# A change to a kernel

A Trainium2 kernel in raw Bass. Each change is traced through the code before it is run; then its result is given, and at the end why.

## The inputs

From the reference program:

~~~python
kernel_name = 'mk_adaln_attn_ffn_d1_seqx_r8_ba4d8b'
~~~

The reference program's inputs, by name, type and shape:

~~~text
x: float32 [8, 128, 512]
itok_B_0_23: int32 [8]
itok_B_4_50: int32 [8]
L0_cond_W: float32 [512, 512]
L0_cond_b: float32 [512]
L0_cond_lora_As: float32 [32, 512, 16]
L0_cond_lora_Bs: float32 [32, 16, 512]
L0_attn_scales_q: float32 [4, 4096]
L0_attn_scales_k: float32 [4, 1024]
L0_attn_scales_v: float32 [4, 1024]
L0_attn_scales_o: float32 [32, 512]
L0_attn_qw_q: int32 [512, 4096]
L0_attn_qw_k: int32 [512, 1024]
L0_attn_qw_v: int32 [512, 1024]
L0_attn_qw_o: int32 [4096, 512]
L0_cond2_A: float32 [64, 512, 16]
L0_cond2_B: float32 [64, 16, 512]
L0_ffn_gamma: float32 [512]
L0_ffn_beta: float32 [512]
L0_ffn_w1: float32 [512, 512]
L0_ffn_b1: float32 [512]
L0_ffn_w3: float32 [512, 512]
L0_ffn_b3: float32 [512]
~~~

## The kernel

This version passes the check below. Parts that the changes do not touch are left out, as marked.

~~~python
import concourse.bass as bass
from concourse import mybir
from contextlib import ExitStack
import numpy as np
F32 = mybir.dt.float32
F32R = mybir.dt.float32r
BF16 = mybir.dt.bfloat16
I32 = mybir.dt.int32
ALU = mybir.AluOpType
ACT = mybir.ActivationFunctionType
AX = mybir.AxisListType
P = 128
B = 8
D = 512
T = B * P
C = D // P
NH, NKV = 32, 8
REP = NH // NKV
R = 16
HALF = T // 2
HB = B // 2
ZERO = 8.0
SCALE = float(1.0 / np.sqrt(np.float32(P)))
MASKED = -3.0e38
MAGIC = 12582912.0
QMAX = 127.0
EPS = 1e-5
TINY = 1e-8
K_ID, K_COS, K_SIN, K_TRI, K_ONE, K_BLK, K_END = 0, P, 2 * P, 3 * P, 4 * P, 5 * P, 5 * P + B
def shape_constants():
    t = np.zeros((P, K_END), np.float32)
    t[:, K_ID:K_ID + P] = np.eye(P, dtype=np.float32)
    inv = (np.float32(1.0) / np.power(np.float32(10000.0), np.arange(0, P, 2, dtype=np.float32) / np.float32(P)))
    ang = (np.arange(P, dtype=np.float32)[None, :] * inv.astype(np.float32)[:, None]).astype(np.float32)
    t[:, K_COS:K_COS + P] = np.concatenate([np.cos(ang), np.cos(ang)], 0)
    t[:, K_SIN:K_SIN + P] = np.concatenate([-np.sin(ang), np.sin(ang)], 0)
    t[:, K_TRI:K_TRI + P] = np.where(np.arange(P)[:, None] >= np.arange(P)[None, :], 0.0, MASKED)
    t[:, K_ONE:K_ONE + P] = 1.0
    t[:, K_BLK:K_BLK + B] = np.arange(P)[:, None] // R == np.arange(B)[None, :]
    return t
def build(nc, x, ids_a, ids_b, W, bias, lora_a, lora_b, sc_q, sc_k, sc_v, sc_o, qw_q, qw_k, qw_v, qw_o,
          low_a, low_b, gamma, beta, w1, b1, w3, b3, out):
    const_dram = nc.inline_tensor(shape_constants(), name="shape_constants").ap()
    ctx = ExitStack()
    with ctx:
        ctx.enter_context(nc.allow_non_contiguous_dma(reason="a bias of 512 values, one per partition"))
        def sb(name, shape, dt=F32):
            return ctx.enter_context(nc.sbuf_tensor(name, shape, dt))
        def sem(name):
            return ctx.enter_context(nc.semaphore(name))
        consts = sb("consts", [P, K_END])
        ident, ones = consts[:, K_ID:K_ID + P], consts[:, K_ONE:K_ONE + P]
        cos, sin = consts[:, K_COS:K_COS + P], consts[:, K_SIN:K_SIN + P]
        low_mask = consts[:, K_BLK:K_BLK + B]
        ident_b = sb("ident_b", [P, P], BF16)
# ... lines 56 to 72 left out
        raw_q = sb("raw_q", [P, 2, HALF])
        raw_kv = sb("raw_kv", [P, 2, HALF])
        swap_q = sb("swap_q", [P, 2, HALF])
        swap_k = sb("swap_k", [P, 2, HALF])
        rope_c = sb("rope_c", [P, 2, HALF])
        rope_s = sb("rope_s", [P, 2, HALF])
        probs = sb("probs", [P, 2, 2, HALF])
        probsT = sb("probsT", [P, 2, HALF])
# ... lines 81 to 95 left out
        WT = sb("WT", [P, C, D])
# ... lines 97 to 99 left out
        x_nat = [o_part[:, b // 3, b % 3, :] for b in range(6)] + [v_flat[:, 0:D], v_flat[:, D:2 * D]]
        W_nat = [raw_q[:, 0, :], raw_q[:, 1, :], raw_kv[:, 0, :], raw_kv[:, 1, :]]
        lA = qT[:, 0, 0:C * P].rearrange("p (c n) -> p c n", c=C)
        lB = qT[:, 0, C * P:C * P + D]
# ... lines 104 to 108 left out
        diag = probsT[:, :, :]
        sc_nat = rope_c[:, 0, :]
        so_nat = rope_c[0:NH, 1, :]
        low_h = kT[:, :]
        q_flat = qT[:, :, :].rearrange("p a (b i) -> p (a b) i", i=D)
        y_ln = [o_part[:, b // 3, b % 3, :] for b in range(6)] + [v_flat[:, 0:D], v_flat[:, D:2 * D]]
        resid = [q_flat[:, b, :] for b in range(4)] + [WT[:, b, :] for b in range(4)]
        y_tmp, y_h, y_g, y_out = raw_q, rope_c, rope_s, probsT
        y_q = w_q
        y_qT = sb("y_qT", [P, 2, 2, C, P], BF16)
# ... lines 119 to 126 left out
        banks = [ctx.enter_context(nc.psum_tensor(f"bank{n}", [P, HALF], F32)) for n in range(8)]
# ... lines 128 to 145 left out
        proj_done, first_group, groups_added = sem("proj_done"), sem("first_group"), sem("groups_added")
        swapped_q, swapped_k = sem("swapped_q"), sem("swapped_k")
        cos_done, sin_done, roped = sem("cos_done"), sem("sin_done"), sem("roped")
        wkv_made, wq_made, wo_made, scales_set = sem("wkv_made"), sem("wq_made"), sem("wo_made"), sem("scales_set")
        vT_done, v_kept = sem("vT_done"), sem("v_kept")
# ... lines 151 to 158 left out
        resT_done, res_kept = sem("resT_done"), sem("res_kept")
        affine_half, affine_done = sem("affine_half"), sem("affine_done")
        yq_made = [sem("y1q_made"), sem("y2q_made")]
        yT_done = [sem("y1T_done"), sem("y2T_done")]
        yT_kept = [sem("y1T_kept"), sem("y2T_kept")]
        ff_done = [sem("ff1_done"), sem("ff2_done")]
        ff_scaled = [sem("ff1_scaled"), sem("ff2_scaled")]
        b1_added, gelu_done = sem("b1_added"), sem("gelu_done")
        res_half, out_made = sem("res_half"), sem("out_made")
        K, V = "k", "v"
        UNITS_0, UNITS_G, ROPES_0, ROPES_G = 8, 12, 6, 10
        def pairs_of_prologue():
            return [(K, 0, 0), (0, 2, 2), (1, 4, 4), (V, 6, None)]
        def pairs_of(g, h, last):
            u, r = UNITS_0 + UNITS_G * g, ROPES_0 + ROPES_G * g
            if last and h >= 2:
                return []
            pairs = {0: [(2, u, r)], 1: [(3, u + 2, r + 2), (K, u + 4, r + 6)],
                     2: [(0, u + 6, r + 4)], 3: [(1, u + 8, r + 8), (V, u + 10, None)]}[h]
            return pairs[:1] if last else pairs
        def over_groups(eng, body):
            body(0, True, False)
            with eng.Fori(1, NKV - 1) as g:
                body(g, False, False)
            body(NKV - 1, False, True)
        def wait(eng, s, n):
            if not isinstance(n, int) or n > 0:
                eng.wait_ge(s, n)
        half = [slice(0, HALF), slice(HALF, T)]
        def raw(kind):
            return raw_kv if kind in (K, V) else raw_q
        def ropes_before(kind, g):
            return ROPES_0 + ROPES_G * g + {2: -2, 3: 0, 0: 2, 1: 4, V: 6}[kind]
        def seq(b):
            return slice(b * P, (b + 1) * P)
        def per_seq(ap):
            return ap.rearrange("p (b n) -> p b n", b=HB)
        def on_each_seq(table):
            return table.unsqueeze(1).broadcast_to([P, HB, P])
        block = ctx.enter_context(nc.Block())
        @block.sync
        def _(sp):
            for b in range(B):
                ia = sp.value_load(ids_a[b:b + 1].unsqueeze(0), min_val=0, max_val=lora_a.shape[0] - 1)
                sp.dma_start(lA[:, :, b * R:(b + 1) * R],
                             lora_a[bass.ds(ia, 1), :, :].rearrange("a (c p) r -> p (a c) r", p=P)).then_inc(d_la, 16)
                sp.dma_start(lB[b * R:(b + 1) * R, :],
                             lora_b[bass.ds(ia, 1), :, :].rearrange("a r o -> (a r) o")).then_inc(d_la, 16)
            def load_kv(g):
                wait(sp, wkv_made, 2 * g)
                for j, w in enumerate((qw_k, qw_v)):
                    sp.dma_start(wkv_i[:, j, :, :], w[:, bass.ds(g * P, P)].rearrange("(c p) n -> p c n", p=P)).then_inc(d_wkv, 16)
            def load_q(g):
                wait(sp, wq_made, REP * g)
                sp.dma_start(wq_i[:, :, :], qw_q[:, bass.ds(g * REP * P, REP * P)].rearrange("(c p) n -> p c n", p=P)).then_inc(d_wq, 16)
            def load_output(g, h):
                m = REP * g + h
                wait(sp, wo_made, m - 1)
                sp.dma_start(wo_i[:, h % 2, :], qw_o[bass.ds(m * P, P), :]).then_inc(d_wo[h % 2], 16)
            load_kv(0)
            load_q(0)
            for b in range(B):
                ib = sp.value_load(ids_b[b:b + 1].unsqueeze(0), min_val=0, max_val=low_a.shape[0] - 1)
                sp.dma_start(nA[:, :, b * R:(b + 1) * R],
                             low_a[bass.ds(ib, 1), :, :].rearrange("a (c p) r -> p (a c) r", p=P)).then_inc(d_na, 16)
                sp.dma_start(nB[b * R:(b + 1) * R, :],
                             low_b[bass.ds(ib, 1), :, :].rearrange("a r i -> (a r) i")).then_inc(d_na, 16)
            for m, row in enumerate((gamma, beta, b1, b3)):
                sp.dma_start(rows[:, m, :], row.partition_broadcast(P)).then_inc(d_rows, 16)
            load_output(0, 0)
            load_output(0, 1)
            def swap(kind, u, before):
                into, done = (swap_k, swapped_k) if kind == K else (swap_q, swapped_q)
                if before is not None:
                    sp.wait_ge(sin_done, before + 2)
                sp.wait_ge(groups_added, 3 * (u + 2))
                for a, b in ((0, P // 2), (P // 2, 0)):
                    sp.dma_start(into[a:a + P // 2, :, :], raw(kind)[b:b + P // 2, :, :]).then_inc(done, 16)
            swap(K, 0, None)
            swap(0, 2, None)
            swap(1, 4, 2)
            load_kv(1)
            load_q(1)
            def body(g, first, last):
                for h in range(REP):
                    pairs = pairs_of(g, h, last)
                    for kind, u, _ in pairs:
                        if kind == K:
                            swap(K, u, 0 if first else ROPES_0 + ROPES_G * (g - 1) + 6)
                        elif kind != V:
                            swap(kind, u, ropes_before(kind, g))
                    if h < 2 or not last:
                        load_output(g + h // 2, (h + 2) % REP)
                    if not last and not isinstance(g, int) or first:
                        if h == 1:
                            load_kv(g + 2)
                        if h == 3:
                            load_q(g + 2)
            body(0, True, False)
            with sp.Fori(1, NKV - 2) as g:
                body(g, False, False)
            body(NKV - 2, False, False)
            body(NKV - 1, False, True)
            for b in range(B):
                sp.wait_ge(out_made, b + 1)
                sp.dma_start(out[b, :, :], y_out[:, b % 2, :]).then_inc(d_out[b % 2], 16)
            for s in d_out:
                sp.wait_ge(s, 16 * (B // 2))
        @block.gpsimd
        def _(pool):
            def set_kv_scales(g):
                for j in range(2):
                    pool.tensor_copy(sc_now[:, REP + j:REP + j + 1, :],
                                     sc_cols[:, bass.ds(NH + NKV * j + g, 1), :]).then_inc(scales_set, 1)
            def set_q_scales(g):
                pool.tensor_copy(sc_now[:, 0:REP, :], sc_cols[:, bass.ds(g * REP, REP), :]).then_inc(scales_set, 1)
            def rope_adds(kind, r, target, free):
                for f in range(2):
                    pool.wait_ge(cos_done, r + f + 1)
                    pool.wait_ge(sin_done, r + f + 1)
                    free(f)
                    pool.tensor_tensor(target[:, half[f]], rope_c[:, f, :], rope_s[:, f, :], ALU.add).then_inc(roped, 1)
            def normalise(n, par, f):
                pool.wait_ge(inv_done, 2 * n + f + 1)
                pr = per_seq(probs[:, par, f, :])
                pool.tensor_tensor(pr, pr, rowinv[:, f, :].unsqueeze(2).broadcast_to([P, HB, P]), ALU.mult).then_inc(probs_done, 1)
            def add_output(n, f):
                unit = 2 * (n - 1) + f
                for c in range(C - 1):
                    pool.wait_ge(o_scaled, 3 * unit + c + 1)
                    wait(pool, o_added, 3 * (unit - 2) + c + 1)
                    a = accT[:, c, half[f]]
                    pool.tensor_tensor(a, a, o_part[:, f, c, :], ALU.add).then_inc(o_added, 1)
            def set_output_scales(n, h):
                wait(pool, o_scaled, 6 * (n - 1))
                wait(pool, o_direct, 2 * (n - 1))
                pool.tensor_copy(so_now[:, h % 2:h % 2 + 1, :], so_cols[:, bass.ds(n, 1), :]).then_inc(so_set, 1)
            pool.wait_ge(scT_kept, 4)
            set_kv_scales(0)
            set_q_scales(0)
            rope_adds(K, 0, kT, lambda f: pool.wait_ge(lin_done, 2 * C))
            rope_adds(0, 2, qT[:, 0, :], lambda f: pool.wait_ge(lin_done, 2 * C))
            rope_adds(1, 4, qT[:, 1, :], lambda f: pool.wait_ge(lowT_done, 2))
            for f in range(2):
                normalise(0, 0, f)
            def body(g, first, last):
                for h in range(REP):
                    n = REP * g + h
                    pairs = pairs_of(g, h, last)
                    ahead = not (last and h == 3)
                    if ahead:
                        normalise(n + 1, (h + 1) % 2, 0)
                    if pairs:
                        kind, u, r = pairs[0]
                        rope_adds(kind, r, qT[:, kind % 2, :], lambda f: pool.wait_ge(scores_done, 2 * n + f + 1))
                    done = UNITS_0 + UNITS_G * g
                    if h == 0 and not last:
                        pool.wait_ge(groups_added, 3 * done)
                        pool.wait_ge(first_group, done)
                        set_kv_scales(g + 1)
                    if h == 1 and not last:
                        pool.wait_ge(groups_added, 3 * (done + 4))
                        pool.wait_ge(first_group, done + 4)
                        set_q_scales(g + 1)
                    if h == 2 and not last:
                        rope_adds(K, r + 2, kT, lambda f: pool.wait_ge(scores_done, 2 * (n + 1) + f + 1))
                    if not (first and h == 0):
                        add_output(n, 0)
                    if ahead:
                        normalise(n + 1, (h + 1) % 2, 1)
                    if not (first and h == 0):
                        add_output(n, 1)
                    set_output_scales(n, h)
            over_groups(pool, body)
            for f in range(2):
                add_output(NH, f)
            pool.wait_ge(d_rows, 64)
            for i in range(B + 4):
                if i < B:
                    pool.wait_ge(ln_done, i + 1)
                    pool.tensor_tensor(y_ln[i], y_ln[i], rows[:, 0, :], ALU.mult).then_inc(affine_half, 1)
                    pool.wait_ge(affine_half, i + 1)
                    pool.tensor_tensor(y_ln[i], y_ln[i], rows[:, 1, :], ALU.add).then_inc(affine_done, 1)
                if 2 <= i < B + 2:
                    b = i - 2
                    pool.wait_ge(ff_scaled[0], b + 1)
                    pool.tensor_tensor(y_h[:, b % 2, :], y_h[:, b % 2, :], rows[:, 2, :], ALU.add).then_inc(b1_added, 1)
                if i >= 4:
                    b = i - 4
                    pool.wait_ge(res_kept, b + 1)
                    if b == 0:
                        pool.wait_ge(ffrow_kept, 2)
                    pool.tensor_tensor(resid[b], resid[b], rows[:, 3, :], ALU.add).then_inc(res_half, 1)
                    pool.wait_ge(res_half, b + 1)
                    pool.wait_ge(ff_scaled[1], b + 1)
                    if b >= 2:
                        pool.wait_ge(d_out[b % 2], 16 * (b // 2))
                    pool.tensor_tensor(y_out[:, b % 2, :], probs[:, 0, b % 2, :], resid[b], ALU.add).then_inc(out_made, 1)
        @block.scalar
        def _(act):
# ... lines 359 to 371 left out
            def load_ff(k):
                m, c = ff_w[k]
                act.dma_start(w_nat[:, k % 2, :], (w1, w3)[m][seq(c), :]).then_inc(d_ff[k % 2], 16)
# ... lines 375 to 383 left out
            for k in range(2 * C):
                c, f = k // 2, k % 2
                act.wait_ge(lin_done, k + 1)
                act.activation(h_hi[:, c, half[f]], banks[k % 4][:, :], ACT.Identity, bias=bias_col[:, c:c + 1]).then_inc(hi_made, 1)
                m, oc = ff_w[k]
                act.wait_ge(ffT_done, k + 1)
# ... lines 390 to 401 left out
            def dequant(dst, src, made):
                act.activation(dst, src, ACT.Copy, bias=-ZERO).then_inc(made, 1)
            def dequant_kv(g, j):
                act.wait_ge(d_wkv, 32 * g + 32)
                dequant(wkv[:, j, :, :], wkv_i[:, j, :, :], wkv_made)
            def dequant_q(g, slot):
                act.wait_ge(d_wq, 16 * g + 16)
                dequant(wq[:, slot, :, :], wq_i[:, :, slot * P:(slot + 1) * P], wq_made)
            def scale_of(kind):
                return {K: REP, V: REP + 1}.get(kind, kind)
            def first(kind, u, f, free):
                free(f)
                act.wait_ge(proj_done, 4 * (u + f) + 1)
                act.activation(raw(kind)[:, f, :], proj_bank[0][:, :], ACT.Copy,
                               scale=sc_now[:, scale_of(kind), 0:1]).then_inc(first_group, 1)
            def after_rope(r):
                def free(f):
                    act.wait_ge(cos_done, r + f + 1)
                    act.wait_ge(sin_done, r + f + 1)
                return free
            def after_v(turned):
                return lambda f: act.wait_ge(vT_done, turned + f + 1)
            def exps(n, par, f):
                act.wait_ge(negmax_done, 2 * n + f + 1)
                for b in range(HB):
                    e = act.activation(probs[:, par, f, seq(b)], score_bank[f][:, seq(b)], ACT.Exp,
                                       bias=negmax[:, f, b:b + 1], scale=SCALE, accum_out=rowsum[:, par, f, b:b + 1])
                e.then_inc(exp_done, 1)
            def keep_values(turned):
                for f in range(2):
                    act.wait_ge(vT_done, turned + f + 1)
                    act.activation(v_now[:, HB * f:HB * f + HB, :], per_seq(flow_bank[f][:, :]), ACT.Copy).then_inc(v_kept, 1)
            def keep_context(n, h, f):
                act.wait_ge(pv_done, 2 * n + f + 1)
                wait(act, o_done, 8 * (n - 2) + 4 * f + 4)
                act.activation(ctx_hi[:, h % 2, half[f]], flow_bank[f][:, :], ACT.Copy).then_inc(ctx_kept, 1)
            def scale_output(n, h, f):
                unit = 2 * (n - 1) + f
                act.wait_ge(so_set, n)
                for c in range(C - 1):
                    act.wait_ge(o_done, 4 * unit + c + 1)
                    wait(act, o_added, 3 * (unit - 2) + c + 1)
                    act.activation(o_part[:, f, c, :], proj_bank[c][:, :], ACT.Copy,
                                   scale=so_now[:, (h - 1) % 2, c:c + 1]).then_inc(o_scaled, 1)
            dequant_kv(0, 0)
            dequant_q(0, 0)
            dequant_kv(0, 1)
            for slot in range(1, REP):
                dequant_q(0, slot)
            act.wait_ge(scales_set, 3)
            nothing = lambda f: None
            for (kind, u, r), free in zip(pairs_of_prologue(), (nothing, nothing, after_rope(2), after_rope(0))):
                for f in range(2):
                    first(kind, u, f, free)
            for f in range(2):
                exps(0, 0, f)
            def body(g, first_body, last):
                for h in range(REP):
                    n = REP * g + h
                    pairs = pairs_of(g, h, last)
                    def project(pair, f):
                        kind, u, r = pair
                        if kind == K:
                            act.wait_ge(scales_set, 3 * (g + 1) + 2)
                        if kind == 0:
                            act.wait_ge(scales_set, 3 * (g + 2))
                        first(kind, u, f, after_v(2 * g) if kind == K else after_rope(ropes_before(kind, g)))
                    after_first = not (first_body and h == 0)
                    ahead = not (last and h == 3)
                    def keep_turned(f):
                        act.wait_ge(probsT_done, 2 * n + f + 1)
                        act.activation(probsT[:, f, :], flow_bank[f][:, :], ACT.Copy).then_inc(probsT_kept, 1)
                    if pairs:
                        project(pairs[0], 0)
                    act.wait_ge(d_wo[h % 2], 16 * (2 * g + h // 2 + 1))
                    wait(act, o_done, 8 * (n - 1))
                    dequant(wo[:, h % 2, :], wo_i[:, h % 2, :], wo_made)
                    if not last:
                        used = 4 * (UNITS_0 + UNITS_G * g)
                        if h == 0:
                            act.wait_ge(proj_done, used)
                            dequant_kv(g + 1, 0)
                            dequant_q(g + 1, 0)
                        if h == 1:
                            dequant_kv(g + 1, 1)
                            dequant_q(g + 1, 1)
                        if h == 2:
                            act.wait_ge(proj_done, used + 8)
                            dequant_q(g + 1, 2)
                        if h == 3:
                            act.wait_ge(proj_done, used + 16)
                            dequant_q(g + 1, 3)
                    if h == 0:
                        keep_values(2 * g)
                    keep_turned(0)
                    if pairs:
                        project(pairs[0], 1)
                    if ahead:
                        exps(n + 1, (h + 1) % 2, 0)
                    if after_first:
                        scale_output(n, h, 0)
                    keep_turned(1)
                    if after_first:
                        scale_output(n, h, 1)
                    for pair in pairs[1:]:
                        project(pair, 0)
                    if ahead:
                        exps(n + 1, (h + 1) % 2, 1)
                    keep_context(n, h, 0)
                    for pair in pairs[1:]:
                        project(pair, 1)
                    keep_context(n, h, 1)
            over_groups(act, body)
# ... lines 515 to 521 left out
            def keep_yT(m, b):
                act.wait_ge(yT_done[m], b + 1)
                act.activation(y_qT[:, m, b % 2, :, :],
                               banks[4 * m + b % 2][:, 0:C * P // 2].bitcast(BF16).rearrange("p (c n) -> p c n", c=C),
                               ACT.Copy).then_inc(yT_kept[m], 1)
# ... lines 527 to 538 left out
        def _(dve):
            own = [0]
            def link(ins):
                own[0] += 1
                ins.then_inc(dve_own, 1)
                dve.wait_ge(dve_own, own[0])
            dve.wait_ge(d_const, 16)
            dve.tensor_scalar(lora_mask[:, :], low_mask, 2.0, None, ALU.mult).then_inc(mask_made, 1)
            dve.tensor_copy(ident_b[:, :], ident).then_inc(consts_made, 1)
            dve.tensor_copy(tri_b[:, :], consts[:, K_TRI:K_TRI + P]).then_inc(consts_made, 1)
            dve.wait_ge(mask_made, 1)
            def quantise(src, top, scale, inv, tmp, dst, made):
                link(dve.tensor_reduce(top, src, AX.X, ALU.max, apply_absolute_value=True))
                link(dve.tensor_scalar(scale, top, 1.0 / QMAX, TINY, ALU.mult, ALU.max))
                link(dve.reciprocal(inv, scale))
                link(dve.tensor_scalar(tmp, src, inv, MAGIC, ALU.mult, ALU.add))
                link(dve.tensor_scalar(tmp, tmp, MAGIC + QMAX, MAGIC - QMAX, ALU.min, ALU.max))
                dve.tensor_scalar(dst, tmp, MAGIC, None, ALU.subtract).then_inc(made, 1)
            def quantise_weights(k):
                m, c = k // C, k % C
                dve.wait_ge(d_ff[k % 2], 16 * (k // 2) + 16)
                if k >= 2:
                    dve.wait_ge(ffT_done, k - 1)
                s = ff_scale[:, m, c:c + 1]
                quantise(w_nat[:, k % 2, :], ff_inv[:, m, c:c + 1], s, ff_inv[:, m, c:c + 1], w_tmp[:, k % 2, :],
                         w_q[:, k % 2, :], ffq_made)
                dve.tensor_scalar(diag[:, m, seq(c)], ident, s, None, ALU.mult).then_inc(diag_made, 1)
            for b in range(1, B, 2):
                dve.wait_ge(xT_done, b + 1)
# ... lines 568 to 579 left out
            for f in range(2):
                dve.wait_ge(u_done, f + 1)
                dve.tensor_tensor(per_seq(uT[:, half[f]]), per_seq(banks[5 + f][:, :]),
                                  lora_mask[:, HB * f:HB * f + HB].unsqueeze(2).broadcast_to([P, HB, P]),
                                  ALU.mult).then_inc(u_kept, 1)
            quantise_weights(0)
            for k in range(2 * C):
# ... lines 587 to 589 left out
                dve.wait_ge(hi_made, k + 1)
                dve.scalar_tensor_tensor(out=h_lo[:, c, half[f]], in0=banks[k % 4][:, :], scalar=bias_col[:, c:c + 1],
                                         in1=h_hi[:, c, half[f]], op0=ALU.add, op1=ALU.subtract).then_inc(lo_made, 1)
            def scale_of(kind):
                return {K: REP, V: REP + 1}.get(kind, kind)
            def add_groups(kind, u, f):
                into = raw(kind)[:, f, :]
                dve.wait_ge(first_group, u + f + 1)
                for j in range(1, C):
                    dve.wait_ge(proj_done, 4 * (u + f) + j + 1)
                    if j > 1:
                        dve.wait_ge(groups_added, 3 * (u + f) + j - 1)
                    dve.scalar_tensor_tensor(out=into, in0=proj_bank[j][:, :],
                                             scalar=sc_now[:, scale_of(kind), j:j + 1], in1=into,
                                             op0=ALU.mult, op1=ALU.add).then_inc(groups_added, 1)
            def rope_cos(kind, u, r, f):
                dve.wait_ge(groups_added, 3 * (u + f) + 3)
                wait(dve, roped, r + f - 1)
                dve.tensor_tensor(per_seq(rope_c[:, f, :]), per_seq(raw(kind)[:, f, :]), on_each_seq(cos), ALU.mult).then_inc(cos_done, 1)
            def rope_sin(kind, r, f, pair):
                swap, swapped = (swap_k, swapped_k) if kind == K else (swap_q, swapped_q)
                dve.wait_ge(swapped, 32 * pair + 32)
                wait(dve, roped, r + f - 1)
                dve.tensor_tensor(per_seq(rope_s[:, f, :]), per_seq(swap[:, f, :]), on_each_seq(sin), ALU.mult).then_inc(sin_done, 1)
            def rope(kind, u, r, pair):
                for f in range(2):
                    rope_cos(kind, u, r, f)
                for f in range(2):
                    rope_sin(kind, r, f, pair)
            def maxima(n, f):
                dve.wait_ge(scores_done, 2 * n + f + 1)
                dve.tensor_reduce(rowmax[:, f, :], per_seq(score_bank[f][:, :]), AX.X, ALU.max).then_inc(max_found, 1)
                dve.wait_ge(max_found, 2 * n + f + 1)
                dve.tensor_scalar(negmax[:, f, :], rowmax[:, f, :], -SCALE, None, ALU.mult).then_inc(negmax_done, 1)
            def inverse(n, par, f):
                dve.wait_ge(exp_done, 2 * n + f + 1)
                wait(dve, probs_done, 2 * (n - 1) + f + 1)
                dve.reciprocal(rowinv[:, f, :], rowsum[:, par, f, :]).then_inc(inv_done, 1)
            def split_context(n, h, f):
                dve.wait_ge(ctx_kept, 2 * n + f + 1)
                dve.tensor_tensor(ctx_lo[:, h % 2, half[f]], flow_bank[f][:, :], ctx_hi[:, h % 2, half[f]],
                                  ALU.subtract).then_inc(ctx_split, 1)
            def add_output(n, h, f):
                unit, c = 2 * (n - 1) + f, C - 1
                dve.wait_ge(so_set, n)
                dve.wait_ge(o_done, 4 * unit + C)
                wait(dve, o_direct, unit - 1)
                a = accT[:, c, half[f]]
                dve.scalar_tensor_tensor(out=a, in0=proj_bank[c][:, :], scalar=so_now[:, (h - 1) % 2, c:c + 1],
                                         in1=a, op0=ALU.mult, op1=ALU.add).then_inc(o_direct, 1)
            dve.wait_ge(scales_set, 3)
            for kind, u, r in pairs_of_prologue():
                for f in range(2):
                    add_groups(kind, u, f)
                if kind != V:
                    rope(kind, u, r, kind if kind != K else 0)
            for f in range(2):
                maxima(0, f)
            for f in range(2):
                inverse(0, 0, f)
            def body(g, first_body, last):
                for h in range(REP):
                    n = REP * g + h
                    pairs = pairs_of(g, h, last)
                    def add_first(f):
                        if pairs:
                            kind, u, r = pairs[0]
                            if kind == 0:
                                dve.wait_ge(scales_set, 3 * (g + 2))
                            add_groups(kind, u, f)
                    def add_second(f):
                        for kind, u, _ in pairs[1:]:
                            if kind == K:
                                dve.wait_ge(scales_set, 3 * (g + 1) + 2)
                            add_groups(kind, u, f)
                    def maxima_ahead(f):
                        if not (last and h == 3):
                            maxima(n + 1, f)
                    def inverse_ahead(f):
                        if not (last and h == 3):
                            inverse(n + 1, (h + 1) % 2, f)
                    def cos_part(f):
                        if pairs:
                            rope_cos(*pairs[0], f)
                    def sin_part(f):
                        if pairs:
                            rope_sin(pairs[0][0], pairs[0][2], f, n + 2)
                    def output_part(f):
                        if not (first_body and h == 0):
                            add_output(n, h, f)
                    add_first(0)
                    maxima_ahead(0)
                    add_first(1)
                    maxima_ahead(1)
                    cos_part(0)
                    inverse_ahead(0)
                    output_part(0)
                    cos_part(1)
                    sin_part(0)
                    output_part(1)
                    sin_part(1)
                    if h == 2 and not last:
                        u, r = UNITS_0 + UNITS_G * g + 4, ROPES_0 + ROPES_G * g + 6
                        rope(K, u, r, g + 1)
                    add_second(0)
                    inverse_ahead(1)
                    add_second(1)
                    for f in range(2):
                        split_context(n, h, f)
# ... lines 699 to 702 left out
            for f in range(2):
                dve.wait_ge(lowh_done, f + 1)
                dve.tensor_tensor(per_seq(low_h[:, half[f]]), per_seq(flow_bank[f][:, :]),
                                  low_mask[:, HB * f:HB * f + HB].unsqueeze(2).broadcast_to([P, HB, P]),
                                  ALU.mult).then_inc(lowh_kept, 1)
            for b in range(B):
                dve.wait_ge(low_done, b + 1)
# ... lines 710 to 712 left out
            for b in range(B):
                ins = dve.bn_aggr(moments[:, b, :], stats[:, b, :])
                if b == B - 1:
                    link(ins)
            link(dve.tensor_scalar(var[:, :], moments[:, :, 1], EPS, None, ALU.add))
            dve.tensor_scalar(rstd[:, 2, :], var[:, :], 0.5, None, ALU.mult).then_inc(var_done, 1)
            dve.wait_ge(std_done, 1)
            link(dve.reciprocal(rstd[:, 0, :], std[:, :]))
            link(dve.tensor_tensor(rstd[:, 1, :], rstd[:, 0, :], rstd[:, 0, :], ALU.mult))
            link(dve.tensor_tensor(rstd[:, 1, :], rstd[:, 1, :], rstd[:, 2, :], ALU.mult))
            link(dve.tensor_scalar(rstd[:, 1, :], rstd[:, 1, :], -1.0, 1.5, ALU.mult, ALU.add))
            link(dve.tensor_tensor(rstd[:, 0, :], rstd[:, 0, :], rstd[:, 1, :], ALU.mult))
            for b in range(B):
                dve.tensor_scalar(y_ln[b], banks[b][:, :], moments[:, b, 0:1], rstd[:, 0, b:b + 1],
                                  ALU.subtract, ALU.mult).then_inc(ln_done, 1)
            def quantise_rows(m, b, src):
                if b >= 2 or m == 1:
                    pass
                quantise(src, y_max[:, m, b:b + 1], y_scale[:, m, b:b + 1], y_inv[:, m, b:b + 1], y_tmp[:, m, :],
                         y_q[:, m, :], yq_made[m])
            for i in range(B + 4):
# ... lines 734 to 739 left out
                if 2 <= i < B + 2:
# ... lines 741 to 744 left out
                    dve.scalar_tensor_tensor(out=y_h[:, b % 2, :], in0=banks[2 + b % 2][:, :], scalar=y_scale[:, 0, b:b + 1],
                                             in1=ff_row[:, 0, :], op0=ALU.mult, op1=ALU.mult).then_inc(ff_scaled[0], 1)
                if 3 <= i < B + 3:
                    b = i - 3
# ... lines 749 to 752 left out
                if i >= 4:
# ... lines 754 to 757 left out
                    dve.scalar_tensor_tensor(out=probs[:, 0, b % 2, :], in0=banks[6 + b % 2][:, :], scalar=y_scale[:, 1, b:b + 1],
                                             in1=ff_row[:, 1, :], op0=ALU.mult, op1=ALU.mult).then_inc(ff_scaled[1], 1)
        @block.tensor
        def _(pe):
# ... lines 762 to 788 left out
            for f in range(2):
                for c in range(C):
                    mm = pe.matmul(banks[5 + f][:, :], lA[:, c, :], accT[:, c, half[f]], start=(c == 0), stop=(c == C - 1))
                mm.then_inc(u_done, 1)
            def turn_weights(k):
                pe.wait_ge(ffq_made, k + 1)
                if k == 0:
                    pe.wait_ge(scT_kept, 4)
                if k == 1:
                    pe.wait_ge(u_kept, 2)
                if k >= 2:
                    pe.wait_ge(ffT_kept, k - 1)
                for c in range(C):
                    mm = pe.transpose(banks[4 + k % 2][:, c * P // 2:(c + 1) * P // 2].bitcast(BF16), w_q[:, k % 2, seq(c)], ident_b[:, :])
                mm.then_inc(ffT_done, 1)
            pe.wait_ge(WT_act, 2)
            pe.wait_ge(WT_dve, 2)
            for k in range(2 * C):
# ... lines 807 to 811 left out
                pe.wait_ge(u_kept, f + 1)
                pe.matmul(banks[k % 4][:, :], lB[:, seq(o)], uT[:, half[f]], start=False, stop=True).then_inc(lin_done, 1)
                turn_weights(k)
            for m in range(2):
# ... lines 816 to 828 left out
            def wait_bank(j, m):
                if j < C - 1:
                    wait(pe, o_scaled, 3 * m + j + 1)
                else:
                    wait(pe, o_direct, m + 1)
            def project(kind, u, f, after=None):
                if f == 0:
                    weights(kind)
                for j in range(C):
                    if after is not None:
                        wait_bank(j, after)
                    if j == 0:
                        wait(pe, first_group, u + f)
                    else:
                        wait(pe, groups_added, 3 * (u + f - 1) + j)
                    w = {K: wkv[:, 0, j, :], V: wkv[:, 1, j, :]}.get(kind)
                    if w is None:
                        w = wq[:, kind, j, :]
                    pe.matmul(proj_bank[j][:, :], w, h_hi[:, j, half[f]], start=True, stop=False)
                    pe.matmul(proj_bank[j][:, :], w, h_lo[:, j, half[f]], start=False, stop=True).then_inc(proj_done, 1)
            def scores(n, par, f):
                wait(pe, exp_done, 2 * (n - 1) + f + 1)
                pe.matmul(score_bank[f][:, :], ident_b[:, :], on_each_seq(tri_b[:, :]), start=True, stop=False)
                for b in range(HB):
                    t = seq(HB * f + b)
                    mm = pe.matmul(score_bank[f][:, seq(b)], qT[:, par, t], kT[:, t], start=False, stop=(b == HB - 1))
                mm.then_inc(scores_done, 1)
            def turn_values(turned, u):
                for f in range(2):
                    pe.wait_ge(groups_added, 3 * (u + f) + 3)
                    for b in range(HB):
                        mm = pe.transpose(flow_bank[f][:, seq(b)], raw_kv[:, f, seq(b)], ident)
                    mm.then_inc(vT_done, 1)
            def output(n, h, f, after=None):
                unit = 2 * (n - 1) + f
                pe.wait_ge(ctx_split, unit + 1)
                pe.wait_ge(wo_made, n)
                for c in range(C):
# ... lines 867 to 873 left out
                    pe.matmul(proj_bank[c][:, :], w, ctx_hi[:, (h - 1) % 2, half[f]], start=True, stop=False)
                    pe.matmul(proj_bank[c][:, :], w, ctx_lo[:, (h - 1) % 2, half[f]], start=False, stop=True).then_inc(o_done, 1)
            made = {}
            def weights(kind):
                s, count = made[kind]
                pe.wait_ge(s, count)
            made.update({K: (wkv_made, 1), V: (wkv_made, 2), 0: (wq_made, 1), 1: (wq_made, 2)})
            for kind, u, r in pairs_of_prologue():
                for f in range(2):
                    project(kind, u, f)
            pe.wait_ge(roped, 4)
            for f in range(2):
                scores(0, 0, f)
            def body(g, first_body, last):
                for h in range(REP):
                    n = REP * g + h
                    pairs = pairs_of(g, h, last)
                    after_first = not (first_body and h == 0)
                    nxt = REP * (g + 1)
                    made.update({2: (wq_made, REP * g + 3), 3: (wq_made, REP * g + 4), K: (wkv_made, 2 * (g + 1) + 1),
                                 V: (wkv_made, 2 * (g + 1) + 2), 0: (wq_made, nxt + 1), 1: (wq_made, nxt + 2)})
                    def project_first(f):
                        if pairs:
                            project(*pairs[0][:2], f, after=2 * (n - 2) + 1)
                    def project_second(f):
                        for pair in pairs[1:]:
                            project(*pair[:2], f, after=2 * (n - 1) + 1)
                    def scores_ahead(f):
                        if last and h == 3:
                            return
                        at = ROPES_0 + ROPES_G * g
                        pe.wait_ge(roped, {0: at, 1: at + 2, 2: at + 4, 3: at + 8}[h])
                        scores(n + 1, (h + 1) % 2, f)
                    def turn_probs(f):
                        wait(pe, ctx_split, 2 * (n - 1) + f + 1)
                        pe.wait_ge(probs_done, 2 * n + f + 1)
                        if h == 0:
                            pe.wait_ge(v_kept, 2 * g + f + 1)
                        for b in range(HB):
                            mm = pe.transpose(flow_bank[f][:, seq(b)], probs[:, h % 2, f, seq(b)], ident)
                        mm.then_inc(probsT_done, 1)
                    def context(f):
                        pe.wait_ge(probsT_kept, 2 * n + f + 1)
                        for b in range(HB):
                            mm = pe.matmul(flow_bank[f][:, seq(b)], v_now[:, HB * f + b, :], probsT[:, f, seq(b)],
                                           start=(b == 0), stop=(b == HB - 1), skip_group_check=True)
                        mm.then_inc(pv_done, 1)
                    project_first(0)
                    scores_ahead(0)
                    if h == 0:
                        for f in range(2):
                            wait(pe, ctx_split, 2 * (n - 1) + f + 1)
                        turn_values(2 * g, UNITS_0 + UNITS_G * g - 2)
                    turn_probs(0)
                    project_first(1)
                    scores_ahead(1)
                    if after_first:
                        output(n, h, 0, after=pairs[0][1] + 1 if pairs else None)
                    turn_probs(1)
                    if after_first:
                        output(n, h, 1)
                    project_second(0)
                    context(0)
                    project_second(1)
                    context(1)
# ... lines 939 to 976 left out
_INS = ['x', 'itok_B_0_23', 'itok_B_4_50', 'L0_cond_W', 'L0_cond_b', 'L0_cond_lora_As', 'L0_cond_lora_Bs',
# ... lines 978 to 980 left out
def kernel(**inputs):
# ... lines 982 to 985 left out
    for name in _INS:
        a = np.ascontiguousarray(inputs[name])
        arrays[f"in_{name}"] = a
        args.append(nc.dram_tensor(f"in_{name}", a.shape, mybir.dt.from_np(a.dtype), kind="ExternalInput").ap())
    out = nc.dram_tensor("out", (B, P, D), F32, kind="ExternalOutput").ap()
# ... lines 991 to 994 left out
~~~

## The check

Each version is built for the chip and then run in the instruction-level simulator with its race detector on. The run must end, and the outputs must be finite and agree with the reference within bounds. A version can fail by a data race, a semaphore race, a deadlock, NaN or inf, wrong values, a read of memory that it has not written, or a refusal by the build. The simulator fills memory that was never written with NaN and refuses most reads of bytes that still belong to an earlier tile. The race detector takes semaphore waits and drains, with what follows from them, as order. Queue order serves between TensorE's matmuls and transposes, except in the row-tile case below; on another engine it does not order a compute instruction's write after an earlier compute instruction's read, whatever the distance. It also counts as data races, when nothing orders them, two engines on one PSUM bank and 32-partition quadrant, reads included; two matmuls from different row tiles of one tiling mode into one bank and quadrant; and two Pool instructions in which different Q7 cores both read or both write the same 16 partitions, the cores being counted from each operand's start partition. A wait on an engine's compute instruction covers its earlier compute instructions. Most reads of SBUF or PSUM bytes last written under another tensor's name are refused, padding included.

## Change 1, to the kernel above

~~~diff
--- before.py
+++ after.py
@@ -168,7 +168,7 @@
         K, V = "k", "v"
         UNITS_0, UNITS_G, ROPES_0, ROPES_G = 8, 12, 6, 10
         def pairs_of_prologue():
-            return [(K, 0, 0), (0, 2, 2), (1, 4, 4), (V, 6, None)]
+            return [(K, 0, 0), (0, 2, 2), (V, 4, None), (1, 6, 4)]
         def pairs_of(g, h, last):
             u, r = UNITS_0 + UNITS_G * g, ROPES_0 + ROPES_G * g
             if last and h >= 2:
@@ -187,6 +187,8 @@
         half = [slice(0, HALF), slice(HALF, T)]
         def raw(kind):
             return raw_kv if kind in (K, V) else raw_q
+        def rope_places(kind):
+            return (raw_kv, swap_k) if kind == K else (rope_c, rope_s)
         def ropes_before(kind, g):
             return ROPES_0 + ROPES_G * g + {2: -2, 3: 0, 0: 2, 1: 4, V: 6}[kind]
         def seq(b):
@@ -230,13 +232,13 @@
             def swap(kind, u, before):
                 into, done = (swap_k, swapped_k) if kind == K else (swap_q, swapped_q)
                 if before is not None:
-                    sp.wait_ge(sin_done, before + 2)
+                    sp.wait_ge(*before)
                 sp.wait_ge(groups_added, 3 * (u + 2))
                 for a, b in ((0, P // 2), (P // 2, 0)):
                     sp.dma_start(into[a:a + P // 2, :, :], raw(kind)[b:b + P // 2, :, :]).then_inc(done, 16)
             swap(K, 0, None)
             swap(0, 2, None)
-            swap(1, 4, 2)
+            swap(1, 6, (sin_done, 4))
             load_kv(1)
             load_q(1)
             def body(g, first, last):
@@ -244,9 +246,9 @@
                     pairs = pairs_of(g, h, last)
                     for kind, u, _ in pairs:
                         if kind == K:
-                            swap(K, u, 0 if first else ROPES_0 + ROPES_G * (g - 1) + 6)
+                            swap(K, u, (roped, 2 if first else ROPES_0 + ROPES_G * (g - 1) + 8))
                         elif kind != V:
-                            swap(kind, u, ropes_before(kind, g))
+                            swap(kind, u, (sin_done, ropes_before(kind, g) + 2))
                     if h < 2 or not last:
                         load_output(g + h // 2, (h + 2) % REP)
                     if not last and not isinstance(g, int) or first:
@@ -273,11 +275,12 @@
             def set_q_scales(g):
                 pool.tensor_copy(sc_now[:, 0:REP, :], sc_cols[:, bass.ds(g * REP, REP), :]).then_inc(scales_set, 1)
             def rope_adds(kind, r, target, free):
+                cos_part, sin_part = rope_places(kind)
                 for f in range(2):
                     pool.wait_ge(cos_done, r + f + 1)
                     pool.wait_ge(sin_done, r + f + 1)
                     free(f)
-                    pool.tensor_tensor(target[:, half[f]], rope_c[:, f, :], rope_s[:, f, :], ALU.add).then_inc(roped, 1)
+                    pool.tensor_tensor(target[:, half[f]], cos_part[:, f, :], sin_part[:, f, :], ALU.add).then_inc(roped, 1)
             def normalise(n, par, f):
                 pool.wait_ge(inv_done, 2 * n + f + 1)
                 pr = per_seq(probs[:, par, f, :])
@@ -311,6 +314,7 @@
                     if pairs:
                         kind, u, r = pairs[0]
                         rope_adds(kind, r, qT[:, kind % 2, :], lambda f: pool.wait_ge(scores_done, 2 * n + f + 1))
+                    set_output_scales(n, h)
                     done = UNITS_0 + UNITS_G * g
                     if h == 0 and not last:
                         pool.wait_ge(groups_added, 3 * done)
@@ -328,7 +332,6 @@
                         normalise(n + 1, (h + 1) % 2, 1)
                     if not (first and h == 0):
                         add_output(n, 1)
-                    set_output_scales(n, h)
             over_groups(pool, body)
             for f in range(2):
                 add_output(NH, f)
@@ -419,6 +422,8 @@
                     act.wait_ge(cos_done, r + f + 1)
                     act.wait_ge(sin_done, r + f + 1)
                 return free
+            def after_k(r):
+                return lambda f: act.wait_ge(roped, r + f + 1)
             def after_v(turned):
                 return lambda f: act.wait_ge(vT_done, turned + f + 1)
             def exps(n, par, f):
@@ -450,7 +455,7 @@
                 dequant_q(0, slot)
             act.wait_ge(scales_set, 3)
             nothing = lambda f: None
-            for (kind, u, r), free in zip(pairs_of_prologue(), (nothing, nothing, after_rope(2), after_rope(0))):
+            for (kind, u, r), free in zip(pairs_of_prologue(), (nothing, nothing, after_k(0), after_rope(2))):
                 for f in range(2):
                     first(kind, u, f, free)
             for f in range(2):
@@ -465,7 +470,8 @@
                             act.wait_ge(scales_set, 3 * (g + 1) + 2)
                         if kind == 0:
                             act.wait_ge(scales_set, 3 * (g + 2))
-                        first(kind, u, f, after_v(2 * g) if kind == K else after_rope(ropes_before(kind, g)))
+                        first(kind, u, f, after_v(2 * g) if kind == K else
+                              after_k(ropes_before(kind, g)) if kind == V else after_rope(ropes_before(kind, g)))
                     after_first = not (first_body and h == 0)
                     ahead = not (last and h == 3)
                     def keep_turned(f):
@@ -602,18 +608,22 @@
                     dve.scalar_tensor_tensor(out=into, in0=proj_bank[j][:, :],
                                              scalar=sc_now[:, scale_of(kind), j:j + 1], in1=into,
                                              op0=ALU.mult, op1=ALU.add).then_inc(groups_added, 1)
-            def rope_cos(kind, u, r, f):
+            def rope_cos(kind, u, r, f, pair):
                 dve.wait_ge(groups_added, 3 * (u + f) + 3)
-                wait(dve, roped, r + f - 1)
-                dve.tensor_tensor(per_seq(rope_c[:, f, :]), per_seq(raw(kind)[:, f, :]), on_each_seq(cos), ALU.mult).then_inc(cos_done, 1)
+                if kind == K:
+                    dve.wait_ge(swapped_k, 32 * pair + 32)
+                else:
+                    wait(dve, roped, r + f - 1)
+                dve.tensor_tensor(per_seq(rope_places(kind)[0][:, f, :]), per_seq(raw(kind)[:, f, :]), on_each_seq(cos), ALU.mult).then_inc(cos_done, 1)
             def rope_sin(kind, r, f, pair):
                 swap, swapped = (swap_k, swapped_k) if kind == K else (swap_q, swapped_q)
                 dve.wait_ge(swapped, 32 * pair + 32)
-                wait(dve, roped, r + f - 1)
-                dve.tensor_tensor(per_seq(rope_s[:, f, :]), per_seq(swap[:, f, :]), on_each_seq(sin), ALU.mult).then_inc(sin_done, 1)
+                if kind != K:
+                    wait(dve, roped, r + f - 1)
+                dve.tensor_tensor(per_seq(rope_places(kind)[1][:, f, :]), per_seq(swap[:, f, :]), on_each_seq(sin), ALU.mult).then_inc(sin_done, 1)
             def rope(kind, u, r, pair):
                 for f in range(2):
-                    rope_cos(kind, u, r, f)
+                    rope_cos(kind, u, r, f, pair)
                 for f in range(2):
                     rope_sin(kind, r, f, pair)
             def maxima(n, f):
@@ -638,11 +648,11 @@
                 dve.scalar_tensor_tensor(out=a, in0=proj_bank[c][:, :], scalar=so_now[:, (h - 1) % 2, c:c + 1],
                                          in1=a, op0=ALU.mult, op1=ALU.add).then_inc(o_direct, 1)
             dve.wait_ge(scales_set, 3)
-            for kind, u, r in pairs_of_prologue():
+            for (kind, u, r), turned in zip(pairs_of_prologue(), (None, (K, 0, 0, 0), (0, 2, 2, 0), (1, 6, 4, 1))):
                 for f in range(2):
                     add_groups(kind, u, f)
-                if kind != V:
-                    rope(kind, u, r, kind if kind != K else 0)
+                if turned:
+                    rope(*turned)
             for f in range(2):
                 maxima(0, f)
             for f in range(2):
@@ -670,7 +680,7 @@
                             inverse(n + 1, (h + 1) % 2, f)
                     def cos_part(f):
                         if pairs:
-                            rope_cos(*pairs[0], f)
+                            rope_cos(*pairs[0], f, n + 2)
                     def sin_part(f):
                         if pairs:
                             rope_sin(pairs[0][0], pairs[0][2], f, n + 2)
~~~

### Trace

1. Hunks in order.
- Prologue order becomes K u=0 r=0, 0 u=2 r=2, V u=4, 1 u=6 r=4.
- `rope_places` gives K `raw_kv` and `swap_k` in place of `rope_c` and `rope_s`.
- sync: `swap` takes a (semaphore, value) pair; K waits on `roped`, q kinds on `sin_done`.
- gpsimd: `rope_adds` reads the new places; `set_output_scales` moves ahead of the scale sets and of both `add_output` calls.
- scalar: `after_k` waits on `roped` before V overwrites `raw_kv`, in prologue and body.
- vector: K cos waits on `swapped_k` and K cos/sin drop the `roped` wait; the prologue ropes of K and 0 come one pair late; `cos_part` passes `n + 2`.

2. Prologue counts. Ropes still run K, 0, 1 on Vector, so `cos_done` and `sin_done` count K as 1-2, 0 as 3-4, 1 as 5-6. Pool's order K(0), 0(2), 1(4) gives `roped` the same numbering. PE's `pe.wait_ge(roped, 4)` therefore still means that K and q0 are ready, and head 1's `at` = 6 means that q1 is ready. `first_group` and `groups_added` follow the unit order 0, 2, 4, 6, which all three engines take from the same function.

3. Can the prologue lock? Vector: groups of K, groups of 0, rope K. Rope K waits `swapped_k` 32; sync issues that after `groups_added` 6, already reached. Pool adds K after `cos_done` and `sin_done` 1, 2, plus `lin_done` 2C from earlier work, giving `roped` 1, 2. Scalar's V `first` waits `roped` 1+f, then Vector adds V's groups (to 18) and ropes 0, whose swap needed `groups_added` 12. Scalar's `first` for 1 waits `cos_done` and `sin_done` 3+f, given by that rope. Sync's swap of 1 waits `sin_done` 4 and `groups_added` 24; rope 1 waits `swapped_q` 64. Every wait points backward, so the chain runs through.

4. Does PE see V at the right units? `turn_values(0, 6)` waits `groups_added` 21 and 24, while V ends at 15 and 18. That is stricter than needed, and Vector reaches 24 without PE's turn. `raw_kv` then still holds V: the next K write waits `after_v(0)`, `vT_done` 1+f. For g=1, V in body 0 has u=18, and turn_values takes 8+12-2 = 18. Weights: V needs `wkv_made` 2 and kind 1 needs `wq_made` 2, both made before the Scalar prologue's `first`. The dequantisation of group 1 waits `proj_done` 32, all eight units, so the order inside them does not matter.

5. `raw_kv` rewritten in place by K cos. Its latest earlier accesses are Vector's group additions (closed by `groups_added` 3(u+f)+3) and the two swap DMAs, which read both halves of the free dimension. Could cos overwrite bytes that a DMA still reads? `dve.wait_ge(swapped_k, 32 * pair + 32)` asks for the full count of both DMAs. The Trainium skill's DMA page says that only the full count tells that all data landed. Body pair number is g+1: for g=0 it is 64, the second K swap's total; for g=6, 256, the eighth. Each matches.

6. V over K's cosine. Pool reads `raw_kv[:, f]` and raises `roped` to r+f+1. Scalar in group g waits `after_k(6+10g+6)`, that is 10g+13+f. Pool's K add at h=2 uses r+2 with r = 6+10g+4, raising `roped` to the same 10g+13+f. For g=0: 13, 14; g=3: 43, 44; g=6: 73, 74. The last group has no V or K. The DMA reads are covered too, through swapped_k, cos_done and roped.

7. `swap_k` rewritten in place by K sin. It follows the DMA writes by `swapped_k`. The next swap must come after Pool's read: g=0 waits `roped` 2, K's prologue adds. g=1 waits 6+0+8 = 14, the group 0 K adds (13, 14). g=6 waits 6+50+8 = 64, and K of group 5 ends at 50+14 = 64. Since `roped` follows both Vector sins, the next DMA increments of `swapped_k` also come after every Vector wait on the old value, four waits now instead of two. No ambiguous count arises.

8. Dropped `roped` waits in K's ropes concern `rope_c` and `rope_s`, which K no longer writes. Do the q ropes still wait enough? Kind 1 in the prologue: r=4, waits 3+f, kind 0's add of that half. Kind 0 in a body, r+4: waits r+3+f, kind 3's add. Kind 1 at r+8 waits r+7+f, K's half f, which on Pool's in-order count stands after kind 0's. Kind 2 of the next group, r+10, waits r+9+f, kind 1's. The q waits hold.

9. Sync q swaps: the value `ropes_before + 2` is what `before + 2` was: kind 2 at g=0 waits `sin_done` 6, kind 1's last; kind 0 waits 10, kind 3's last; kind 1 waits 12, kind 0's last. `pairs_of_prologue` feeds none of these waits. The Python calls match: `rope_cos(*pairs[0], f, n + 2)` has five arguments and `pairs[0]` is never K; the `turned` tuples have four fields.

10. Could the moved `set_output_scales(n, h)` overwrite a scale in use? Slot h%2 held head n-2, read in `scale_output(n-1)` and Vector's `add_output(n-1)`. Their final counts are `o_scaled` 3(2(n-2)+2) = 6(n-1) and `o_direct` 2(n-1), just the two waits. At n=2: 6 and 2. Head n-1's slot is the other one. Position in the body gives no protection that the waits lack. For n=0 `so_cols` must be ready: its filling is left out, but the call still follows `normalise(0, …)`, thus `inv_done` and the Scalar prologue.

11. Can that earlier wait lock? Pool in body n needs Scalar's scale_output(n-1, 1). Its inputs: `so_set` n-1, `o_done` from PE output in body n-1, and `o_added` of unit 2(n-3)+1, added by Pool in body n-2. PE there needs `probs_done` 2(n-1)+2, from Pool body n-2, and `roped` for head n: at h=3 that is at+8, given in Pool's h=2 body. Scalar's waits on `scales_set` before that point: kind 0 at h=2 needs Pool's h=1 set, K's at h=1 needs the h=0 set and comes after scale_output anyway. Vector up to output_part(1) of body n-1 needs inverse(n,0), with `probs_done` 2(n-1)+1, again old. Nothing comes from Pool body n. Part of `output` is left out; its visible argument `pairs[0][1] + 1` names units of body n-1, so nothing printed reverses this.

12. Could V's new wait on Pool's K add at h=2 close a ring? That add waits `scores_done` 2(n+1)+f+1 with n at h=2, issued by PE in body h=2 after `roped` at+4, older. It also now sits behind set_output_scales(n), needing only body n-1. Scalar asks at h=3, after its scale_output calls. PE's h=3 `scores_ahead` already needs that same K add. No ring.

13. Operands: Pool reads SBUF only, fp32, all starting at partition 0; cos and sin in place use identical patterns in one instruction. Aliases such as `W_nat` keep the tensor's own name, and `sc_nat`/`so_nat` in `rope_c` are overwritten later than before. Some aliases are in the left-out lines; `swap_k` still receives its first K data from the same DMA. No new storage.

14. Weighing: no fault found. The riskiest access is Vector's in-place write of `raw_kv` against the swap DMAs and then Scalar's V write; `dve.wait_ge(swapped_k, 32 * pair + 32)` and `act.wait_ge(roped, r + f + 1)` close it. The remaining doubt is in the unseen part of `output` and the aliases. The forecast is a pass.

Verdict before the run: it passes the check (chance of passing: 91 in 100).

### Result

The version passed the check.

## Why change 1 passed

A near version deadlocked:

~~~text
DeadlockException: Deadlock detected!
simulate(): machine quiescent with 21 timeline(s) still parked — deadlock:
  Core 0: DVE waits for ACT, ACT waits for DVE.
  The program has branches, so an instruction said to be still to come may never run.
  Core 0: DVE is stuck at I-2813 (EventSemaphore, just before kernel.py:608): first_group (Sem143) is 4 and must be >= 5. ACT I-1517 (Activation, kernel.py:418) would add 1, but comes 1 instruction after I-1516, where ACT is stuck; 31 more instructions would add to it.
  Core 0: ACT is stuck at I-1516 (EventSemaphore, just before kernel.py:4
~~~

From that version to this one:

~~~diff
--- before.py
+++ after.py
@@ -169,5 +169,5 @@
         UNITS_0, UNITS_G, ROPES_0, ROPES_G = 8, 12, 6, 10
         def pairs_of_prologue():
-            return [(K, 0, 0), (0, 2, 2), (1, 4, 4), (V, 6, None)]
+            return [(K, 0, 0), (0, 2, 2), (V, 4, None), (1, 6, 4)]
         def pairs_of(g, h, last):
             u, r = UNITS_0 + UNITS_G * g, ROPES_0 + ROPES_G * g
@@ -239,5 +239,5 @@
             swap(K, 0, None)
             swap(0, 2, None)
-            swap(1, 4, (sin_done, 4))
+            swap(1, 6, (sin_done, 4))
             load_kv(1)
             load_q(1)
@@ -456,5 +456,5 @@
             act.wait_ge(scales_set, 3)
             nothing = lambda f: None
-            for (kind, u, r), free in zip(pairs_of_prologue(), (nothing, nothing, after_rope(2), after_k(0))):
+            for (kind, u, r), free in zip(pairs_of_prologue(), (nothing, nothing, after_k(0), after_rope(2))):
                 for f in range(2):
                     first(kind, u, f, free)
@@ -649,11 +649,9 @@
                                          in1=a, op0=ALU.mult, op1=ALU.add).then_inc(o_direct, 1)
             dve.wait_ge(scales_set, 3)
-            turned = None
-            for kind, u, r in pairs_of_prologue():
+            for (kind, u, r), turned in zip(pairs_of_prologue(), (None, (K, 0, 0, 0), (0, 2, 2, 0), (1, 6, 4, 1))):
                 for f in range(2):
                     add_groups(kind, u, f)
                 if turned:
                     rope(*turned)
-                turned = (kind, u, r, 0 if kind == K else kind)
             for f in range(2):
                 maxima(0, f)
~~~

Vector now turns the prologue ropes of K and 0 one pair late, so Scalar's wait before overwriting a raw buffer must name a rope that Vector issues before it needs that Scalar write. The code decides this.

The near version kept the order K, 0, 1, V. Vector ran the groups of K, the groups of 0, the rope of K, then `add_groups(1, 4, 0)`, which waits `first_group` 5. Scalar writes that unit only after `after_rope(2)`, which waits `cos_done` 3 and `sin_done` 3. Those come from the rope of 0, which Vector issues only after the groups of 1. The message shows the Vector half: `first_group` is 4 and must be at least 5. Scalar's semaphore is cut off; from the code it is likely `cos_done`.

Here V stands between 0 and 1. Scalar's V waits `after_k(0)`, that is `roped` 1 and 2, and the rope of K precedes the groups of V. The tuple `(0, 2, 2, 0)`, paired with V, puts the rope of 0 right after V's groups and before the groups of 1. Scalar's wait for kind 1 can then be met, and `first_group` goes on to 7 and 8.

In the loop, V's overwrite waits for `roped` 10g+13+f, which Pool's K add at h=2 reaches exactly.

The trace in hindsight. The forecast was right. Step 3 decided it: it walked Vector and Scalar through the new prologue and placed the rope of 0 ahead of kind 1's `first`, the very link that the near version lacks. Steps 5 to 7 close the in-place use of `raw_kv` and `swap_k`; 64, 256, 10g+13+f and 64 recount correctly. Steps 10, 11 and 13 rested in part on left-out lines: the filling of `so_cols`, part of `output`, and some aliases. The pass settles these for the simulator only; a chip was not run.

To carry over. When a software pipeline delays one engine's consumer stage by a step, check for each buffer reuse that the release awaited by the other engine is issued before the delayed engine blocks on that engine's next write.
